# A change to a kernel

A Trainium2 kernel in raw Bass. Each change is traced through the code before it is run; then its result is given, and at the end why.

## The inputs

From the reference program:

~~~python
kernel_name = 'mk_decoder_postln_d1_seqx_r4_0be323'
~~~

The reference program's inputs, by name, type and shape:

~~~text
x: float32 [16, 256, 256]
ctx_1024: float32 [16, 256, 256]
L0_attn_A: float32 [256]
L0_attn_B: float32 [256, 256]
L0_attn_W: float32 [256, 256]
L0_attn_b: float32 [256]
L0_xattn_Wq: float32 [256, 256]
L0_xattn_bq: float32 [256]
L0_xattn_Wk: float32 [256, 256]
L0_xattn_bk: float32 [256]
L0_xattn_Wv: float32 [256, 256]
L0_xattn_bv: float32 [256]
L0_xattn_Wo: float32 [256, 256]
L0_xattn_bo: float32 [256]
L0_ffn_router_w1: float32 [256, 128]
L0_ffn_router_w2: float32 [128, 16]
L0_ffn_w1: float32 [16, 256, 512]
L0_ffn_w2: float32 [16, 256, 512]
L0_ffn_w3: float32 [16, 512, 256]
~~~

## The kernel

This version passes the check below. Parts that the changes do not touch are left out, as marked.

~~~python
from contextlib import ExitStack
import concourse.bass as bass
from concourse import mybir
F32 = mybir.dt.float32
F32R = mybir.dt.float32r
U32 = mybir.dt.uint32
BF16 = mybir.dt.bfloat16
ALU = mybir.AluOpType
ACT = mybir.ActivationFunctionType
AX = mybir.AxisListType
P = 128
NB = 16
S = 256
D = 256
KT = D // P
TT = S // P
NH = 16
DH = D // NH
HG = 4
NG = NH // HG
# ... lines 21 to 27 stand in the diff
FF = 512
FT = FF // P
NC2 = NB // 2
EPS = 1e-5
MASKED = -4e9
BIG = 3e38
class Iter:
# ... lines 35 to 38 left out
    def lin(self, a, c):
        return self.j * (self.unit * a) + (a * self.r + c)
    def pairs(self, a, d):
        return self.j * (self.unit // 2 * a) + a * ((self.r + d) // 2 + 1)
    def batch(self, d):
        return not self.fixed or 0 <= self.i + d < NB
    def at_least(self, n):
        return not self.fixed or self.i >= n
def counts(value):
    return not isinstance(value, int) or value > 0
# ... lines 49 to 52 left out
def refine_deviation(pool, met, var, guess, tmp, rstd, chain, before, ready):
    met()
    pool.tensor_scalar(rstd, var, EPS, None, ALU.add)
    pool.tensor_tensor(tmp, guess, guess, ALU.mult).then_inc(chain, 1)
    pool.wait_ge(chain, before + 1)
    pool.tensor_tensor(tmp, tmp, rstd, ALU.mult).then_inc(chain, 1)
    pool.wait_ge(chain, before + 2)
    met()
    pool.tensor_scalar(tmp, tmp, -0.5, 1.5, ALU.mult, ALU.add).then_inc(chain, 1)
    pool.wait_ge(chain, before + 3)
    pool.tensor_tensor(rstd, guess, tmp, ALU.mult).then_inc(ready, 1)
def mixing(nc, dram, keep):
    with ExitStack() as ctx:
        def sb(name, *shape, dt=F32):
            return ctx.enter_context(nc.sbuf_tensor(name, [P, *shape], dt))
        def ps(name):
            return ctx.enter_context(nc.psum_tensor(name, [P, 512], F32))
        def sem(name):
            return ctx.enter_context(nc.semaphore(name))
# ... lines 72 to 75 left out
        wo = sb("wo", NG, D)
        rw1 = sb("rw1", KT, HID)
        cos, sin = sb("cos", S), sb("sin", S)
# ... lines 79 to 84 left out
        xin = [sb(f"xin{n}", TT, D) for n in range(2)]
        state = sb("state", KT, S)
        xb = sb("xb", TT, D)
        pre = {n: sb(f"pre_{n}", TT, D) for n in "YO"}
        stats, mv, rstd = ({n: sb(f"{name}_{n}", TT, *rest) for n in "YO"}
                           for name, rest in (("stats", (6,)), ("mv", (2,)), ("rstd", ())))
        log, guess, newton = ({n: sb(f"{name}_{n}", TT) for n in "YO"} for name in ("log", "guess", "newton"))
        x1 = [sb(f"x1_{n}", TT, D) for n in range(4)]
# ... lines 93 to 99 stand in the diff
        q_stack = [sb(f"q_stack{n}", 2, NH // 2, S, dt=F32R) for n in range(2)]
        k_stack = [sb(f"k_stack{n}", NH // 2, S, dt=F32R) for n in range(2)]
        vp = [sb(f"vp{n}", TT, NH, 2 * DH) for n in range(2)]
        scored = [sb(f"scored{n}", TT, SPAN) for n in range(2)]
        nmax = [sb(f"nmax{n}", 32) for n in range(NG)]
        nmaxT = [sb(f"nmaxT{n}", P, dt=F32R) for n in range(2)]
        probsT = [sb(f"probsT{n}", HG, 2, SPAN) for n in range(2)]
# ... lines 107 to 110 left out
        attnT = [sb(f"attnT{n}", NG, S) for n in range(2)]
# ... lines 112 to 116 left out
        attn = [ps(f"attn{n}") for n in range(2)]
        dve_met, pool_met, sp_met = sem("dve_met"), sem("pool_met"), sem("sp_met")
        const_in = {n: sem(f"const_{n}") for n in ("wb", "ww", "wq", "wk", "wv", "wo", "rw1", "rope", "band", "ident",
                                                   "columns", "b_mix", "bv")}
        wo_zeroed, bf_ready = sem("wo_zeroed"), sem("bf_ready")
# ... lines 122 to 128 stand in the diff
        ln_chain, log_chain, guess_ready, newton_chain, rstd_ready = (
            {n: sem(f"{name}_{n}") for n in "YO"}
            for name in ("ln_chain", "log_chain", "guess_ready", "newton_chain", "rstd_ready"))
        x1_ready, x2_ready, x2_kept = sem("x1_ready"), sem("x2_ready"), sem("x2_kept")
        rope_chain = sem("rope_chain")
        rot_chain, rot_ready, turned, high_ready, low_ready, stacked = (
            [sem(f"{name}_{x}") for x in "kq"]
            for name in ("rot_chain", "rot_ready", "turned", "high_ready", "low_ready", "stacked"))
        score_ready, scored_ready = sem("score_ready"), sem("scored_ready")
        nmax_turned, nmax_kept, nmax_in = sem("nmax_turned"), sem("nmax_kept"), sem("nmax_in")
        scoreT_ready, probs_ready = sem("scoreT_ready"), sem("probs_ready")
        attn_ready, attnT_ready = sem("attn_ready"), sem("attnT_ready")
        sums_ready, sums_log_ready, rough_ready = sem("sums_ready"), sem("sums_log_ready"), sem("rough_ready")
        inverse_chain, inverse_ready = sem("inverse_chain"), sem("inverse_ready")
        weight = lambda name: dram[name].rearrange("(k p) n -> p k n", p=P)
        wo_rows = dram["WoT"].rearrange("(g q d) n -> q d g n", g=NG, q=HG)
        FIXED = 4 + 2 + NG
        PARTS = (("high", "high", "low"), ("high", "low", "high"))
        STACK_DMAS = 2 * 3
        block = ctx.enter_context(nc.Block())
        DELAY = {"U": -2, "Y": -2, "X": -1, "K": -1, "Q": -1, "V": -1, "O": 2, "OX": 2, "R": 2}
        def uses(it, name, before=0):
            return it.lin(1, 1 - DELAY[name] - before)
        def there(it, name):
            return it.batch(-DELAY[name])
        def bank(name):
            return work[0 if name in ORDER[0] else 1]
        def earlier(it, name):
            names = ORDER[0] if name in ORDER[0] else ORDER[1]
# ... lines 158 to 162 left out
            return None, 0
        def group(t, lag):
            return (t - lag) // HG
        def has(it, n):
            return it.batch(0) if n >= 0 else it.batch(-1)
# ... lines 168 to 175 stand in the diff
            load_x(0, 0)
            sp.dma_start(ww[:], weight("mix_WT")).then_inc(const_in["ww"], 16)
            load_c(0, 0)
            sp.dma_start(wk[:], weight("WkT")).then_inc(const_in["wk"], 16)
            sp.dma_start(cos[:], dram["cos"]).then_inc(const_in["rope"], 16)
            sp.dma_start(sin[:], dram["sin"]).then_inc(const_in["rope"], 16)
            sp.dma_start(wq[:], weight("WqT")).then_inc(const_in["wq"], 16)
            load_x(1, 1)
            sp.dma_start(wv[:], weight("WvT")).then_inc(const_in["wv"], 16)
            sp.wait_ge(wo_zeroed, 1)
            for q in range(HG):
                sp.dma_start(wo[32 * q:32 * q + DH, :, :], wo_rows[q]).then_inc(const_in["wo"], 16)
            sp.dma_start(wo[DH:DH + 1, 0, :], dram["bo"].partition_broadcast(1)).then_inc(const_in["wo"], 16)
            sp.dma_start(rw1[:], weight("rw1")).then_inc(const_in["rw1"], 16)
            sp.wait_ge(fixed_set, FIXED)
            def met():
                sp.sem_inc(sp_met, 1)
            def maxima(it, g):
                if has(it, g):
                    sp.wait_ge(nmax_kept, it.lin(NG, g + 1))
                    met()
                    par = (it.r + (g < 0)) % 2
                    f = 2 * (g % NG)
# ... lines 199 to 221 stand in the diff
                        met()
                        sp.wait_ge(xb_ready, it.lin(1, 1))
# ... lines 224 to 242 stand in the diff
                for r in (2, 3, 4, 5):
                    step(Iter(j, r, 4))
            for i in (14, 15, 16, 17):
                step(Iter(0, i, 4))
            sp.wait_ge(x2_kept, 16 * NB + 1)
        @block.gpsimd
        def _(pool):
            nc.gpsimd.memset(wo[:], 0.0).then_inc(wo_zeroed, 1)
            for n in range(2):
# ... lines 252 to 264 stand in the diff
                                        ALU.subtract).then_inc(low_ready[which], 1)
            def inverse_deviation(it, n):
                pool.wait_ge(guess_ready[n], uses(it, n))
                refine_deviation(pool, met, mv[n][:, :, 1], guess[n][:], newton[n][:], rstd[n][:],
                                 newton_chain[n], it.lin(3, -3 * DELAY[n]), rstd_ready[n])
            def inverse_sums(it, g):
                b = g % 2
                pool.wait_ge(rough_ready, it.lin(NG, g + 1))
                nc.gpsimd.tensor_tensor(inverse[b][:], sums[b][:], rough[b][:], ALU.mult).then_inc(inverse_chain, 1)
                pool.wait_ge(inverse_chain, it.lin(2 * NG, 2 * g + 1))
                met()
                nc.gpsimd.tensor_scalar(inverse[b][:], inverse[b][:], -1.0, 2.0, ALU.mult, ALU.add).then_inc(inverse_chain, 1)
                pool.wait_ge(inverse_chain, it.lin(2 * NG, 2 * g + 2))
                nc.gpsimd.tensor_tensor(inverse[b][:], inverse[b][:], rough[b][:], ALU.mult).then_inc(inverse_ready, 1)
            def step(it):
# ... lines 280 to 300 stand in the diff
                    if not it.at_least(-1):
                        pool.wait_ge(const_in["b_mix"], 16)
                    else:
# ... lines 304 to 309 stand in the diff
                    inverse_sums(it, -1)
            for i in (-2, -1, 0, 1):
                step(Iter(0, i, 4))
            with pool.Fori(0, 3) as j:
# ... lines 314 to 318 left out
        def _(pe):
            def first_use(it, name, const, n=1):
                if it.fixed and it.i == DELAY[name]:
                    pe.wait_ge(const_in[const], 16 * n)
            def begin(it, name):
                other, before = earlier(it, name)
                if other is not None:
                    pe.wait_ge(freed[other], uses(it, other, before) + FREED_EARLY.get(other, 0))
                return bank(name)
            def heads(it, t):
                if it.batch(0):
                    par = it.r % 2
                    if counts(it.lin(NH, t - 1)):
                        pe.wait_ge(scored_ready, it.lin(NH, t - 1))
                    if t == 0:
                        for s in stacked:
                            pe.wait_ge(s, it.lin(16 * STACK_DMAS, 16 * STACK_DMAS))
                    for q in range(TT):
                        mm = nc.tensor.matmul(score[t % 2][:, q * SPAN:(q + 1) * SPAN],
                                              q_stack[par][0:TOP, t % 2, t // 2, q * P:(q + 1) * P],
                                              k_stack[par][0:TOP, t // 2, q * FIRST:q * FIRST + SPAN], start=True, stop=True)
                    mm.then_inc(score_ready, 1)
            def turn_maxima(it, t):
                g = group(t, 5)
                if has(it, g):
                    pe.wait_ge(scored_ready, it.lin(NH, HG * (g + 1)))
                    if counts(it.lin(NG, g - 3)):
                        pe.wait_ge(attnT_ready, it.lin(NG, g - 3))
                    nc.tensor.transpose(attn[g % 2][0:32, S:S + P], nmax[g % NG][:], ident[:]).then_inc(nmax_turned, 1)
            def turned_heads(it, t):
                u = t - LAG
                if has(it, u):
                    par = (it.r + (u < 0)) % 2
                    g, v = u // HG, u % NH
                    if counts(it.lin(NH, u - 1)):
                        pe.wait_ge(probs_ready, it.lin(NH, u - 1))
                    if u % HG == 0:
                        pe.wait_ge(nmax_in, it.lin(32 * NG, 32 * (g + 1)))
                    f, k = v // 2, v % 2
                    out = scoreT[v % 2][:, 0:2 * SPAN]
                    nc.tensor.matmul(out, ident_bf[:], band_bf[:, k, :].unsqueeze(1).to_broadcast([P, 2, SPAN]),
                                     start=True, stop=False)
                    nc.tensor.matmul(out, k_stack[par][0:TOP + 1, f, k * P:(k + 1) * P],
# ... lines 362 to 368 stand in the diff
                    pe.wait_ge(freed["V"], it.lin(1, 1 if g >= 0 else 0))
                    if has(it, g + 2):
                        pe.wait_ge(nmax_kept, it.lin(NG, g + 3))
                    else:
                        pe.wait_ge(attnT_ready, it.lin(NG, g - 1))
                    for k in range(TT):
                        for q in range(HG):
                            mm = nc.tensor.matmul(attn[g % 2][32 * q:32 * q + 32, k * FIRST:k * FIRST + SPAN],
                                                  vp[vpar][:, k, HG * (g % NG) + q, :],
# ... lines 378 to 380 left out
            def project(it, name, w, x, turned_x=False):
                out = begin(it, name)
                for n in range(TT):
                    for k in range(KT):
                        cols = slice(n * P, (n + 1) * P)
# ... lines 386 to 394 left out
            def step(it):
                fill = it.fixed and it.i == -1
                for t in range(NH):
                    heads(it, t)
# ... lines 399 to 405 stand in the diff
                        pe.wait_ge(c_in[(it.r + 1) % 2], it.pairs(16, 1))
                        project(it, "K", wk, cT[(it.r + 1) % 2])
                    if t == 0 and there(it, "X"):
                        first_use(it, "X", "ident")
                        pe.wait_ge(x1_ready, it.lin(1, 2))
                        transposed(it, "X", x1[(it.r + 1) % 4])
                    if t == 3 and there(it, "Q"):
# ... lines 413 to 420 stand in the diff
                        for g in range(NG):
                            mm = nc.tensor.matmul(bank("O")[:, n * D:(n + 1) * D], attnT[it.r % 2][:, g, n * P:(n + 1) * P],
# ... lines 423 to 440 stand in the diff
                        pe.wait_ge(freed["OX"], uses(it, "OX") + FREED_EARLY["OX"])
                        w = begin(it, "R")
                        for k in range(KT):
                            mm = nc.tensor.matmul(w[:, 0:S], rw1[:, k, :], x2T[:, k, :],
                                                  start=(k == 0), stop=(k == KT - 1))
                        mm.then_inc(ready["R"], 1)
            for i in (-2, -1):
                step(Iter(0, i, 4))
            pe.wait_ge(bf_ready, 2)
            for i in (0, 1):
# ... lines 451 to 457 stand in the diff
                    step(Iter(j, r, 4))
            for i in (14, 15, 16, 17):
                step(Iter(0, i, 4))
        @block.scalar
        def _(act):
            act.dma_start(acol[:], dram["mix_A"]).then_inc(const_in["columns"], 16)
            act.dma_start(bq[:], dram["bq"]).then_inc(const_in["columns"], 16)
            act.dma_start(bk[:], dram["bk"]).then_inc(const_in["columns"], 16)
            act.dma_start(b_mix[:], dram["mix_b"].partition_broadcast(P)).then_inc(const_in["b_mix"], 16)
            act.dma_start(ident[:], dram["ident"]).then_inc(const_in["ident"], 16)
            act.dma_start(band[:], dram["band"].rearrange("(t p) k -> p t k", p=P)).then_inc(const_in["band"], 16)
            act.dma_start(bv[:], dram["bv"].partition_broadcast(P)).then_inc(const_in["bv"], 16)
            act.wait_ge(const_in["columns"], 48)
            act.sem_inc(x2_kept, 1)
            for name, n in FREED_EARLY.items():
                act.sem_inc(freed[name], n)
            act.preload_act_table_set("natural_log_exp_and_others")
            def exponentials(it, t):
                u = t - LAG
                if has(it, u):
                    g = u // HG
                    act.wait_ge(scoreT_ready, it.lin(NH, u + 1))
                    if counts(it.lin(NG, g - 1)):
                        act.wait_ge(attn_ready, it.lin(NG, g - 1))
                    nc.scalar.activation(probsT[g % 2][:, u % HG, :, :].rearrange("p a s -> p (a s)"),
# ... lines 483 to 496 stand in the diff
                    act.wait_ge(sums_log_ready, it.lin(NG, g + 1))
                    nc.scalar.activation(rough[g % 2][:], sums_log[:], ACT.Exp, scale=-1.0).then_inc(rough_ready, 1)
            def estimate(it, n):
                act.wait_ge(ln_chain[n], it.lin(2, 2 - 2 * DELAY[n]))
                estimate_deviation(act, mv[n][:, :, 1], log[n][:], guess[n][:], log_chain[n], it.lin(1, -DELAY[n]), guess_ready[n])
            def biased(it, which):
                name, bias = "KQ"[which], (bk, bq)[which]
                act.wait_ge(ready[name], uses(it, name))
                if it.at_least(0):
                    act.wait_ge(low_ready[which], it.lin(1, 1))
                for k in range(KT):
                    a = nc.scalar.activation(raw[which][:, k, :], bank(name)[:, k * S:(k + 1) * S],
                                             ACT.Identity, bias=bias[:, k:k + 1])
                a.then_inc(freed[name], 1)
            def heighten(it, which):
                act.wait_ge(turned[which], it.lin(1, 2))
                if it.at_least(0):
                    act.wait_ge(stacked[which], it.lin(16 * STACK_DMAS, 16 * STACK_DMAS))
                nc.scalar.copy(high[which][:], raw[which][:]).then_inc(high_ready[which], 1)
            def columns(it, name, out):
                act.wait_ge(ready[name], uses(it, name))
                nc.scalar.copy(out[:].rearrange("p k s -> p (k s)"), bank(name)[:]).then_inc(freed[name], 1)
# ... lines 519 to 544 stand in the diff
                        nc.scalar.copy(r1[:, bass.ds(it.lin(S, -2 * S), S)], bank("R")[:, 0:S]).then_inc(freed["R"], 1)
            for i in (-2, -1, 0, 1):
                step(Iter(0, i, 4))
            with act.Fori(0, 3) as j:
                for r in (2, 3, 4, 5):
# ... lines 550 to 553 left out
        def _(dve):
            for n in range(2):
                nc.vector.memset(vp[n][:], 1.0).then_inc(fixed_set, 1)
                nc.vector.memset(k_stack[n][TOP:P].bitcast(F32), 1.0).then_inc(fixed_set, 1)
            for n in range(NG):
                nc.vector.memset(nmax[n][:], 0.0).then_inc(fixed_set, 1)
            dve.wait_ge(const_in["columns"], 48)
            def met():
                dve.sem_inc(dve_met, 1)
            turn = [d ^ 4 for d in range(32)]
            sums_from = [DH + d % DH for d in range(32)]
            def maxima(it, t):
                if it.batch(0):
                    g = t // HG
                    if it.fixed and it.i == 0 and t == 0:
                        dve.wait_ge(fixed_set, FIXED)
                    dve.wait_ge(score_ready, it.lin(NH, t + 1))
                    if t % HG == 0 and it.at_least(1):
                        dve.wait_ge(nmax_turned, it.lin(NG, g - 3))
                    met()
                    for q in range(TT):
                        col = HG * (t % 2) + 2 * (t // 2 % 2) + q
                        op = nc.vector.tensor_tensor_reduce(
                            scored[t % 2][:, q, :], score[t % 2][:, q * SPAN:(q + 1) * SPAN], band[:, q, :],
                            -1.0, BIG, ALU.add, ALU.min, nmax[g][:, col:col + 1])
                    op.then_inc(scored_ready, 1)
            def statistics(it, n, added):
                dve.wait_ge(ready[n], uses(it, n))
                nc.vector.tensor_tensor(pre[n][:].rearrange("p t d -> p (t d)"), bank(n)[:],
                                        added[:].rearrange("p t d -> p (t d)"), ALU.add).then_inc(freed[n], 1)
                dve.wait_ge(freed[n], uses(it, n))
# ... lines 585 to 588 left out
                met()
# ... lines 590 to 592 left out
            def normalise(it, n, out, done):
                dve.wait_ge(rstd_ready[n], uses(it, n))
                for t in range(TT):
                    op = nc.vector.tensor_scalar(out[:, t, :], pre[n][:, t, :], mv[n][:, t, 0:1], rstd[n][:, t:t + 1],
                                                 ALU.subtract, ALU.mult)
                op.then_inc(done, 1)
            def rotated(it, which):
                dve.wait_ge(freed["KQ"[which]], uses(it, "KQ"[which]))
                met()
                nc.vector.stream_shuffle(rot[which][:].rearrange("p k s -> p (k s)"),
                                         raw[which][:].rearrange("p k s -> p (k s)"), turn).then_inc(rot_chain[which], 1)
                dve.wait_ge(rot_chain[which], it.lin(1, 2))
                if not which and not it.at_least(0):
                    dve.wait_ge(const_in["rope"], 32)
                nc.vector.tensor_tensor(rot[which][:], rot[which][:], sin[:].unsqueeze(1).to_broadcast([P, KT, S]),
                                        ALU.mult).then_inc(rot_ready[which], 1)
# ... lines 609 to 621 stand in the diff
                    if t == 3 and there(it, "K"):
# ... lines 623 to 640 stand in the diff
                        for const in ("ident", "band"):
# ... lines 642 to 648 stand in the diff
                        if not it.at_least(0):
                            dve.wait_ge(const_in["bv"], 16)
                            dve.wait_ge(fixed_set, FIXED)
                        for k in range(TT):
                            op = nc.vector.tensor_tensor(vp[(it.r + 1) % 2][:, k, :, 0:DH],
# ... lines 654 to 660 stand in the diff
            with dve.Fori(0, 3) as j:
                for r in (2, 3, 4, 5):
                    step(Iter(j, r, 4))
            for i in (14, 15, 16, 17):
                step(Iter(0, i, 4))
def routing(nc, dram, keep):
    G = NB * NE // P
    GB = NB // G
    with ExitStack() as ctx:
        def sb(name, *shape, dt=F32):
            return ctx.enter_context(nc.sbuf_tensor(name, [P, *shape], dt))
        def sem(name):
            return ctx.enter_context(nc.semaphore(name))
# ... lines 674 to 686 left out
        turned = [ctx.enter_context(nc.psum_tensor(f"turnedr{n}", [P, 512], F32)) for n in range(2 * G)]
        rw2_in, zeroed, placed, silu_done = sem("rw2_in"), sem("zeroed"), sem("placed"), sem("silu_done")
        logits_ready, nmax_ready, exp_done = sem("logits_ready"), sem("nmax_ready"), sem("exp_done")
        chain, picked, rows_turned = sem("chain"), sem("picked"), sem("rows_turned")
        acc_set = sem("acc_set")
        block = ctx.enter_context(nc.Block())
        @block.sync
        def _(sp):
            sp.dma_start(rw2[:], dram["rw2"]).then_inc(rw2_in, 16)
            sp.dma_start(row_base[:], dram["row_base"]).then_inc(rw2_in, 16)
            sp.dma_start(slot_base[:], dram["slot_base"]).then_inc(rw2_in, 16)
            for c in range(NC2):
                sp.dma_start(dram["acc"][c], dram["x2"][c * 2 * S:(c + 1) * 2 * S, :]).then_inc(acc_set, 16)
# ... lines 700 to 718 left out
        def _(pe):
# ... lines 720 to 728 left out
            for g in range(G):
                for n, src in enumerate((token, weight)):
                    nc.tensor.transpose(turned[2 * g + n][:, 0:P], src[g][:].rearrange("p a s -> p (a s)"),
                                        ident[:]).then_inc(rows_turned, 1)
        @block.vector
        def _(dve):
# ... lines 735 to 743 left out
            nc.vector.tensor_scalar(nmax[:], nmax[:], -1.0, None, ALU.mult).then_inc(nmax_ready, 1)
# ... lines 745 to 782 left out
def experts(nc, dram, keep):
    CB = NC2 // 2
    W = CB * P
    with ExitStack() as ctx:
        def sb(name, *shape, dt=F32):
            return ctx.enter_context(nc.sbuf_tensor(name, [P, *shape], dt))
        def ps(name):
            return ctx.enter_context(nc.psum_tensor(name, [P, 512], F32))
        def sem(name):
            return ctx.enter_context(nc.semaphore(name))
        ident, row_of, slot_of, weight_of = keep["ident"], keep["row_of"], keep["slot_of"], keep["weight_of"]
        SHAPES = ((KT, FF), (KT, FF), (FT, D))
        raw = [sb(f"raw{n}", *shape) for n, shape in enumerate(SHAPES)]
# ... lines 796 to 799 left out
        rows = sb("rows", NC2, D)
# ... lines 801 to 815 left out
        raw_in, w_hi_ready, w_lo_ready = sem("raw_in"), sem("w_hi_ready"), sem("w_lo_ready")
        rows_taken, slots_taken, pool_met = sem("rows_taken"), sem("slots_taken"), sem("pool_met3")
        rows_in = [sem(f"rows_in{n}") for n in range(2)]
        rows_turned, xT_hi_ready, xT_lo_ready = sem("rows_turned3"), sem("xT_hi_ready"), sem("xT_lo_ready")
        product_ready, gate_ready, hidden_ready = sem("product_ready"), sem("gate_ready"), sem("hidden_ready")
        h_hi_ready, h_lo_ready = sem("h_hi_ready"), sem("h_lo_ready")
        y_ready, y_scaled = sem("y_ready"), sem("y_scaled")
        added = [sem(f"added{c}") for c in range(NC2)]
        last_in = [sem(f"last_in{c}") for c in range(NC2)]
        log_chain, guess_ready, newton_chain = sem("log_chain3"), sem("guess_ready3"), sem("newton_chain3")
        ln, rstd_ready, ln_done, out_done = sem("ln"), sem("rstd_ready3"), sem("ln_done"), sem("out_done")
# ... lines 827 to 836 left out
        def _(sp):
            def load(it):
                if it.at_least(1):
                    sp.wait_ge(w_lo_ready, it.lin(3, 0))
                for n, name in enumerate(("w1", "w2", "w3")):
                    src = dram[name][bass.ds(it.i, 1)].rearrange("o (k p) f -> p (o k) f", p=P)
                    sp.dma_start(raw[n][:], src).then_inc(raw_in, 16)
            all_experts(sp, load)
            for c in range(NC2):
                sp.wait_ge(added[c], 16 * NE)
                sp.dma_start(last[:, c, :, :], dram["acc"][c].rearrange("(t p) d -> p t d", p=P)).then_inc(last_in[c], 16)
# ... lines 848 to 853 left out
        def _(pool):
            def gather(it, h):
                par = it.r % 2
# ... lines 857 to 859 left out
                for m in range(CB):
                    c = CB * h + m
                    nc.gpsimd.indirect_dma_start(
                        rows[:, c, :], None, dram["x2"],
                        bass.IndirectOffsetOnAxis(ap=rows_now[par][:, c:c + 1], axis=0)).then_inc(rows_in[h], 16)
# ... lines 865 to 869 left out
            def scatter(it, h):
                for m in range(CB):
# ... lines 872 to 876 left out
                    nc.gpsimd.indirect_dma_start(
                        dram["acc"][c], bass.IndirectOffsetOnAxis(ap=slots_now[it.r % 2][:, c:c + 1], axis=0),
                        y[m][:], None, compute_op=ALU.add).then_inc(added[c], 16)
# ... lines 880 to 903 left out
        def _(pe):
# ... lines 905 to 920 left out
            def up(it, h):
                par = it.r % 2
# ... lines 923 to 934 left out
            def down(it, h):
                par = it.r % 2
# ... lines 937 to 959 left out
        def _(act):
            def split_weights(it):
                par = it.r % 2
# ... lines 963 to 965 left out
                for n in range(3):
                    nc.scalar.copy(w_hi[par][n][:], raw[n][:]).then_inc(w_hi_ready, 1)
# ... lines 968 to 1018 left out
        def _(dve):
            def split_weights(it):
                par = it.r % 2
                for n in range(3):
                    dve.wait_ge(w_hi_ready, it.lin(3, n + 1))
                    nc.vector.tensor_tensor(w_lo[par][n][:], raw[n][:], w_hi[par][n][:], ALU.subtract).then_inc(w_lo_ready, 1)
# ... lines 1025 to 1033 left out
            def multiply(it, h):
                for f in range(FT):
# ... lines 1036 to 1038 left out
                    nc.vector.tensor_tensor(hidden[f % 2][:], gate[f % 2][:], value_bank[f % 2][:],
                                            ALU.mult).then_inc(hidden_ready, 1)
# ... lines 1041 to 1073 left out
def program(nc, dram):
    with ExitStack() as ctx:
        def sb(name, *shape):
            return ctx.enter_context(nc.sbuf_tensor(name, [P, *shape], F32))
# ... lines 1078 to 1086 left out
def kernel(**inputs):
# ... lines 1088 to 1104 left out
    rows = np.arange(P)
# ... lines 1106 to 1117 left out
    dram = {k: nc.dram_tensor(f"in_{k}", v.shape, F32, kind="ExternalInput").ap() for k, v in arrays.items()}
    dram["x2"] = nc.dram_tensor("x2_rows", (NB * S, D), F32, kind="Internal").ap()
    dram["acc"] = [nc.dram_tensor(f"acc_rows{c}", (2 * S, D), F32, kind="Internal").ap() for c in range(NC2)]
    dram["out"] = nc.dram_tensor("out_0", (NB, S, D), F32, kind="ExternalOutput").ap()
# ... lines 1122 to 1124 left out
~~~

## The check

Each version is built for the chip and then run in the instruction-level simulator with its race detector on. The run must end, and the outputs must be finite and agree with the reference within bounds. A version can fail by a data race, a semaphore race, a deadlock, NaN or inf, wrong values, a read of memory that it has not written, or a refusal by the build. The simulator fills memory that was never written with NaN and refuses most reads of bytes that still belong to an earlier tile.

## Change 1, to the kernel above

~~~diff
--- before.py
+++ after.py
@@ -21,7 +21,7 @@
 WINDOW = 50
 SPAN = P + WINDOW
 FIRST = P - WINDOW
-LAG = 10
+LAG = 9
 HID = 128
 NE = 16
 CAP = 64
@@ -93,7 +93,7 @@
         x1T = sb("x1T", KT, S)
         raw = [sb("raw_k", KT, S), sb("raw_q", KT, S)]
         rot = [sb("rot_k", KT, S), sb("rot_q", KT, S)]
-        rope = sb("rope", KT, S)
+        rope = [sb("rope_k", KT, S), sb("rope_q", KT, S)]
         high, low = ([sb(f"{name}_{x}", KT, S, dt=F32R) for x in "kq"] for name in ("high", "low"))
         STACK = 3 * DH
         TOP = 2 * STACK
@@ -122,7 +122,7 @@
         x_in = [sem(f"x_in{n}") for n in range(2)]
         c_in = [sem(f"c_in{n}") for n in range(2)]
         fixed_set = sem("fixed_set")
-        ORDER = (("X", "Q", "U", "OX"), ("K", "O", "Y", "V", "R"))
+        ORDER = (("X", "Q", "U", "Y", "OX"), ("K", "O", "V", "R"))
         ready, freed = ({n: sem(f"{what}_{n}") for names in ORDER for n in names} for what in ("ready", "freed"))
         FREED_EARLY = {"OX": 1, "R": 1}
         xb_ready = sem("xb_ready")
@@ -168,8 +168,8 @@
         @block.sync
         def _(sp):
             def load_x(par, b):
+                sp.dma_start(xin[par][:], dram["x"][b].rearrange("(t p) d -> p t d", p=P)).then_inc(x_in[par], 16)
                 sp.dma_start(xT[par][:], dram["xT"][b].rearrange("(k p) s -> p k s", p=P)).then_inc(x_in[par], 16)
-                sp.dma_start(xin[par][:], dram["x"][b].rearrange("(t p) d -> p t d", p=P)).then_inc(x_in[par], 16)
             def load_c(par, b):
                 sp.dma_start(cT[par][:], dram["cT"][b].rearrange("(k p) s -> p k s", p=P)).then_inc(c_in[par], 16)
             sp.dma_start(wb[:], weight("mix_BT")).then_inc(const_in["wb"], 16)
@@ -199,23 +199,20 @@
                     for a in range(2):
                         sp.dma_start(q_stack[par][TOP:TOP + 1, a, f:f + 2, :].bitcast(F32),
                                      nmaxT[g % 2][HG * a:HG * a + HG, :].bitcast(F32)).then_inc(nmax_in, 16)
-            def stack(it, which):
+            def stack(it, which, kind):
+                part, landed = (high, high_ready) if kind == "high" else (low, low_ready)
                 par = (it.r + 1) % 2
-                if it.at_least(1):
-                    sp.wait_ge(scoreT_ready, it.lin(NH, 0))
-                for kind, part, landed in (("high", high, high_ready), ("low", low, low_ready)):
-                    sp.wait_ge(landed[which], it.lin(1, 2))
-                    met()
-                    for c in range(3):
-                        if PARTS[which][c] == kind:
-                            for a in range(2):
-                                rows = slice(STACK * a + DH * c, STACK * a + DH * c + DH)
-                                dst = q_stack[par][rows, a] if which else k_stack[par][rows]
-                                src = part[which][64 * a:64 * a + 64].rearrange("p f s -> p (f s)")
-                                sp.dma_start(dst.rearrange("d (k f) s -> d k (f s)", f=KT).bitcast(F32),
-                                             src.bitcast(F32)).then_inc(stacked[which], 16)
+                sp.wait_ge(landed[which], it.lin(1, 2))
+                met()
+                for c in range(3):
+                    if PARTS[which][c] == kind:
+                        for a in range(2):
+                            rows = slice(STACK * a + DH * c, STACK * a + DH * c + DH)
+                            dst = q_stack[par][rows, a] if which else k_stack[par][rows]
+                            src = part[which][64 * a:64 * a + 64].rearrange("p f s -> p (f s)")
+                            sp.dma_start(dst.rearrange("d (k f) s -> d k (f s)", f=KT).bitcast(F32),
+                                         src.bitcast(F32)).then_inc(stacked[which], 16)
             def step(it):
-                maxima(it, -1)
                 if it.batch(2):
                     if it.at_least(0):
                         sp.wait_ge(ready["V"], uses(it, "V", 1))
@@ -224,19 +221,24 @@
                         met()
                         load_x(it.r % 2, it.lin(1, 2))
                     load_c(it.r % 2, it.lin(1, 2))
+                maxima(it, -1)
                 maxima(it, 0)
                 if there(it, "K"):
-                    stack(it, 0)
+                    if it.at_least(1):
+                        sp.wait_ge(scoreT_ready, it.lin(NH, 0))
+                    stack(it, 0, "high")
                 maxima(it, 1)
                 if there(it, "Q"):
-                    stack(it, 1)
+                    stack(it, 0, "low")
+                    stack(it, 1, "high")
+                    stack(it, 1, "low")
+                maxima(it, 2)
                 if there(it, "O"):
                     sp.wait_ge(x2_ready, it.lin(1, -1))
                     sp.wait_ge(ready["OX"], uses(it, "OX"))
                     met()
                     sp.dma_start(dram["x2"][bass.ds(it.lin(S, -2 * S), S), :].rearrange("(t p) d -> p t d", p=P),
                                  x2cur[:]).then_inc(x2_kept, 16)
-                maxima(it, 2)
             for i in (-1, 0, 1):
                 step(Iter(0, i, 4))
             with sp.Fori(0, 3) as j:
@@ -252,13 +254,14 @@
                 nc.gpsimd.memset(q_stack[n][:].bitcast(F32), 0.0).then_inc(fixed_set, 1)
             def met():
                 pool.sem_inc(pool_met, 1)
+            def cosine(it, which):
+                pool.wait_ge(freed["KQ"[which]], uses(it, "KQ"[which]))
+                nc.gpsimd.tensor_tensor(rope[which][:], raw[which][:], cos[:].unsqueeze(1).to_broadcast([P, KT, S]),
+                                        ALU.mult).then_inc(rope_chain, 1)
             def rotate(it, which):
-                pool.wait_ge(freed["KQ"[which]], uses(it, "KQ"[which]))
-                nc.gpsimd.tensor_tensor(rope[:], raw[which][:], cos[:].unsqueeze(1).to_broadcast([P, KT, S]),
-                                        ALU.mult).then_inc(rope_chain, 1)
                 pool.wait_ge(rope_chain, it.lin(2, 3 + which))
                 pool.wait_ge(rot_ready[which], it.lin(1, 2))
-                nc.gpsimd.tensor_tensor(raw[which][:], rope[:], rot[which][:], ALU.add).then_inc(turned[which], 1)
+                nc.gpsimd.tensor_tensor(raw[which][:], rope[which][:], rot[which][:], ALU.add).then_inc(turned[which], 1)
             def lower(it, which):
                 pool.wait_ge(high_ready[which], it.lin(1, 2))
                 nc.gpsimd.tensor_tensor(low[which][:], raw[which][:], high[which][:].bitcast(F32),
@@ -280,21 +283,6 @@
                 behind = it.batch(-1)
                 if behind:
                     inverse_sums(it, -4)
-                if there(it, "K"):
-                    if not it.at_least(0):
-                        pool.wait_ge(const_in["rope"], 32)
-                    rotate(it, 0)
-                if behind:
-                    inverse_sums(it, -3)
-                if there(it, "Q"):
-                    lower(it, 0)
-                    rotate(it, 1)
-                if there(it, "O"):
-                    inverse_deviation(it, "O")
-                if behind:
-                    inverse_sums(it, -2)
-                if there(it, "Q"):
-                    lower(it, 1)
                 if there(it, "U"):
                     par = it.r % 2
                     pool.wait_ge(x_in[par], it.pairs(32, 2))
@@ -304,6 +292,22 @@
                         pool.wait_ge(x1_ready, it.lin(1, 2))
                     nc.gpsimd.tensor_tensor(xb[:], xin[par][:], b_mix[:].unsqueeze(1).to_broadcast([P, TT, D]),
                                             ALU.add).then_inc(xb_ready, 1)
+                if there(it, "K"):
+                    if not it.at_least(0):
+                        pool.wait_ge(const_in["rope"], 32)
+                    cosine(it, 0)
+                    rotate(it, 0)
+                    cosine(it, 1)
+                if behind:
+                    inverse_sums(it, -3)
+                if there(it, "Q"):
+                    rotate(it, 1)
+                    lower(it, 0)
+                    lower(it, 1)
+                if behind:
+                    inverse_sums(it, -2)
+                if there(it, "O"):
+                    inverse_deviation(it, "O")
                 if there(it, "Y"):
                     inverse_deviation(it, "Y")
                 if behind:
@@ -362,7 +366,7 @@
                                      q_stack[par][0:TOP + 1, :, f, k * FIRST:k * FIRST + SPAN],
                                      start=False, stop=True).then_inc(scoreT_ready, 1)
             def gather(it, t):
-                g = group(t, 15)
+                g = group(t, 14)
                 if has(it, g):
                     vpar = (it.r + (g < 0)) % 2
                     pe.wait_ge(probs_ready, it.lin(NH, HG * (g + 1)))
@@ -399,7 +403,7 @@
                     if t in (1, 5, 9, 13):
                         turn_maxima(it, t)
                     turned_heads(it, t)
-                    if t in (3, 7, 11, 15):
+                    if t in (2, 6, 10, 14):
                         gather(it, t)
                     if t == (0 if fill else 1) and there(it, "K"):
                         first_use(it, "K", "wk")
@@ -413,8 +417,8 @@
                         first_use(it, "Q", "wq")
                         pe.wait_ge(freed["X"], uses(it, "X"))
                         project(it, "Q", wq, x1T)
-                    if t in (4, 5) and there(it, "O"):
-                        n = t - 4
+                    if t in (4, 7) and there(it, "O"):
+                        n = (t - 4) // 3
                         if n == 0:
                             begin(it, "O")
                             pe.wait_ge(attnT_ready, it.lin(NG, -NG))
@@ -423,18 +427,18 @@
                                                   wo[:, g, :], start=(g == 0), stop=(g == NG - 1))
                         if n == TT - 1:
                             mm.then_inc(ready["O"], 1)
-                    if t == 8 and there(it, "U"):
+                    if t == 5 and there(it, "U"):
                         first_use(it, "U", "wb")
                         pe.wait_ge(x_in[it.r % 2], it.pairs(32, 2))
                         project(it, "U", wb, xT[it.r % 2])
-                    if t == 10 and there(it, "Y"):
+                    if t == 8 and there(it, "Y"):
                         first_use(it, "Y", "ww")
                         pe.wait_ge(freed["U"], uses(it, "U"))
                         project(it, "Y", ww, state, turned_x=True)
-                    if t == 12 and there(it, "OX"):
+                    if t == 13 and there(it, "OX"):
                         pe.wait_ge(x2_ready, it.lin(1, -1))
                         transposed(it, "OX", x2cur)
-                    if t == 13 and there(it, "V"):
+                    if t == 11 and there(it, "V"):
                         first_use(it, "V", "wv")
                         project(it, "V", wv, cT[(it.r + 1) % 2], turned_x=True)
                     if t == 15 and there(it, "R"):
@@ -451,7 +455,7 @@
                 step(Iter(0, i, 4))
             pe.wait_ge(const_in["wo"], 16 * (HG + 1))
             pe.wait_ge(const_in["rw1"], 16)
-            pe.wait_ge(freed["U"], 4)
+            pe.wait_ge(freed["Y"], 4)
             pe.wait_ge(freed["V"], 3)
             with pe.Fori(0, 3) as j:
                 for r in (2, 3, 4, 5):
@@ -483,14 +487,14 @@
                                          scoreT[u % 2][:, 0:2 * SPAN], ACT.Exp,
                                          scale=1.0 / DH ** 0.5).then_inc(probs_ready, 1)
             def keep_maxima(it, t):
-                g = group(t, 6)
+                g = group(t, 5)
                 if has(it, g):
                     act.wait_ge(nmax_turned, it.lin(NG, g + 1))
                     if counts(it.lin(32 * NG, 32 * (g - 1))):
                         act.wait_ge(nmax_in, it.lin(32 * NG, 32 * (g - 1)))
                     nc.scalar.copy(nmaxT[g % 2][0:2 * HG, :], attn[g % 2][0:2 * HG, S:S + P]).then_inc(nmax_kept, 1)
             def invert_sums(it, t):
-                g = group(t, 17)
+                g = group(t, 16)
                 if has(it, g):
                     act.wait_ge(sums_ready, it.lin(NG, g + 1))
                     nc.scalar.activation(sums_log[:], sums[g % 2][:], ACT.Ln).then_inc(sums_log_ready, 1)
@@ -519,26 +523,26 @@
             def step(it):
                 fill = it.fixed and it.i == -1
                 for t in range(NH):
+                    if t in (1, 5, 9, 13):
+                        keep_maxima(it, t)
                     exponentials(it, t)
-                    if t in (2, 6, 10, 14):
-                        keep_maxima(it, t)
                     if t == (1 if fill else 2) and there(it, "K"):
                         biased(it, 0)
                     if t == 1 and there(it, "X"):
                         columns(it, "X", x1T)
-                    if t in (1, 5, 9, 13):
+                    if t in (0, 4, 8, 12):
                         invert_sums(it, t)
                     if t == 4 and there(it, "Q"):
                         biased(it, 1)
-                    if t == 6 and there(it, "K"):
+                    if t == 5 and there(it, "K"):
                         heighten(it, 0)
-                    if t == 8 and there(it, "O"):
+                    if t == 9 and there(it, "O"):
                         estimate(it, "O")
-                    if t == 10 and there(it, "Q"):
+                    if t == 7 and there(it, "Q"):
                         heighten(it, 1)
-                    if t == 13 and there(it, "OX"):
+                    if t == 14 and there(it, "OX"):
                         columns(it, "OX", x2T)
-                    if t == 14 and there(it, "Y"):
+                    if t == 10 and there(it, "Y"):
                         estimate(it, "Y")
                     if t == 15 and there(it, "R"):
                         act.wait_ge(ready["R"], uses(it, "R"))
@@ -609,13 +613,13 @@
             def step(it):
                 for t in range(NH):
                     maxima(it, t)
-                    if t % 4 == 0 and it.batch(-1):
-                        g = group(t, 16)
+                    if t % 4 == 3 and has(it, group(t, 15)):
+                        g = group(t, 15)
                         dve.wait_ge(attn_ready, it.lin(NG, g + 1))
                         met()
                         nc.vector.stream_shuffle(sums[g % 2][:], attn[g % 2][:, 0:S], sums_from).then_inc(sums_ready, 1)
-                    if t % 4 == 3 and it.batch(-1):
-                        g = group(t, 19)
+                    if t % 4 == 2 and it.batch(-1):
+                        g = group(t, 18)
                         dve.wait_ge(inverse_ready, it.lin(NG, g + 1))
                         nc.vector.tensor_tensor(attnT[(it.r + 1) % 2][:, g % NG, :], attn[g % 2][:, 0:S], inverse[g % 2][:],
                                                 ALU.mult).then_inc(attnT_ready, 1)
@@ -623,18 +627,18 @@
                         rotated(it, 0)
                     if t == 5 and there(it, "Q"):
                         rotated(it, 1)
-                    if t == 6 and there(it, "O"):
+                    if t == 8 and there(it, "O"):
                         statistics(it, "O", x1[(it.r - 2) % 4])
-                    if t == 9 and there(it, "U"):
+                    if t == 6 and there(it, "U"):
                         dve.wait_ge(ready["U"], uses(it, "U"))
                         for k in range(KT):
                             op = nc.vector.tensor_tensor_scan(state[:, k, :], acol[:, k:k + 1].to_broadcast([P, S]),
                                                               bank("U")[:, k * S:(k + 1) * S], 0.0, ALU.mult, ALU.add)
                         op.then_inc(freed["U"], 1)
-                    if t == 10 and there(it, "O"):
+                    if t == 11 and there(it, "O"):
                         dve.wait_ge(x2_kept, it.lin(16, -31))
                         normalise(it, "O", x2cur, x2_ready)
-                    if t == 12 and there(it, "Y"):
+                    if t == 9 and there(it, "Y"):
                         dve.wait_ge(xb_ready, it.lin(1, 3))
                         statistics(it, "Y", xb)
                     if it.fixed and it.i == -2 and t == 14:
@@ -642,7 +646,7 @@
                             dve.wait_ge(const_in[const], 16)
                         nc.vector.tensor_copy(ident_bf[:], ident[:]).then_inc(bf_ready, 1)
                         nc.vector.tensor_copy(band_bf[:], band[:]).then_inc(bf_ready, 1)
-                    if t == 14 and there(it, "V"):
+                    if t == 12 and there(it, "V"):
                         dve.wait_ge(ready["V"], uses(it, "V"))
                         if it.at_least(1):
                             dve.wait_ge(attn_ready, it.lin(NG, 0))
@@ -654,7 +658,7 @@
                                                          bank("V")[:, k * D:(k + 1) * D].rearrange("p (h d) -> p h d", d=DH),
                                                          bv[:].rearrange("p (h d) -> p h d", d=DH), ALU.add)
                         op.then_inc(freed["V"], 1)
-                    if t == 15 and there(it, "Y"):
+                    if t == 13 and there(it, "Y"):
                         normalise(it, "Y", x1[(it.r + 2) % 4], x1_ready)
             for i in (-2, -1, 0, 1):
                 step(Iter(0, i, 4))
~~~

### Trace

1. The hunks, in order.
 - `LAG` goes from 10 to 9.
 - `rope` becomes two tensors.
 - `ORDER` moves Y into the `work[0]` list.
 - `load_x` swaps its two DMAs.
 - SP: `stack` is split by kind, its `scoreT_ready` wait moves out, and the `maxima` calls and the x2 store are reordered.
 - Pool: `cosine` is split from `rotate`, and the `xb` add moves up.
 - PE: `gather` lag is 14 and runs at t=2,6,10,14. O runs at 4 and 7, U 5, Y 8, V 11, OX 13. The pre-loop wait is on `freed["Y"]`.
 - ACT: `keep_maxima` lag is 5, runs at t=1,5,9,13 and stands before `exponentials`. `invert_sums` lag is 16, and the other calls move.
 - DVE: shuffles run at t%4==3, `attnT` at t%4==2, and the other calls move.

2. `rope`. Who orders the chain? Pool issues cosine 0, then `rope_chain >= 2i+3`, rotate 0, cosine 1, and later `>= 2i+4`. At i=-1 these are 1 and 2. Cosine 1 is issued only after rotate 0's wait, so the counts are unambiguous. `rope[which]` is rewritten after `freed["KQ"[which]]`. That follows `low_ready`, which follows `turned`, so the old read is over. Both tensors are written before they are read. The growth is 2 KiB per partition.

3. Work banks. `work[0]` runs X at 0, Q 3, U 5, Y 8, OX 13. `work[1]` runs K 1, O 4 to 7, V 11, R 15. Both match `ORDER`. O's second half at t=7 uses `start` on other columns of its bank. The first half's sum is already complete, and start clears bits rather than data, as the Trainium skill's PSUM page says. Before the loop, `freed["Y"] >= 4` covers Y's uses at steps -2 to 1, the last on `work[0]`. The body of `earlier` is left out.

4. `load_x` and `xb`. Both DMAs count on `x_in`, and every wait takes multiples of 32, so the swap is harmless. Pool's `xb` at step i waits `x1_ready >= i+2`, which DVE gives at t=13 of step i-1. That comes after the Y statistics of that step read `xb`. Pool's part in that increment, `inverse_deviation(it, "Y")`, precedes the wait. No cycle.

5. Gather and sums. At t=2, g=(2-14)//4=-3 needs exponentials up to u=-9, which ACT does at t=0. At t=14, g=0 needs u=3, done at t=12. For its bank, g=0 waits `nmax_kept >= 4i+3`, and group 2 is turned and kept at t=13. DVE does attnT(-4) at t=2, shuffle(-3) at t=3, attnT(-3) at t=6. The shuffle at t=15 takes g=0 under `has`, so batch 15's group 0 is covered at i=15 and i=16 adds none. The old interleaving of `sums` and `inverse` survives.

6. `vp` and `x1`. DVE rewrites `vp` for batch i+1 after `attn_ready >= 4i`, and the gather of g=-1 is at t=10. `x1[(r+2)%4]` equals `x1[(r-2)%4]`, but statistics O (t=8) waits on its own `freed` before normalise Y (t=13) writes. Both close.

7. Stacks. At step i the high K stack waits `scoreT_ready >= 16i`, so batch i-1's last turned head (t=8) is over. The low K and both Q stacks follow on SP's in-order issue and inherit that wait. `heighten` still waits `stacked >= 96(i+1)` before overwriting `high`. No cycle appears: SP needs ACT t=5, then t=9, then Pool's `lower(1)`, then ACT t=13. PE needs maxima(2) only at the next t=1.

8. `nmax_in`. Each `maxima(g)` issues two DMAs, adding 32 to one shared semaphore. PE waits `nmax_in >= 32*(g+1)` (plus 128i) at the first head of group g, u=4g. Can group g+1's increments be in flight while that wait is pending? SP issues maxima(g+1) after `nmax_kept` reaches g+2, that is, after ACT's keep(g+1).
 - Old: keep(g+1) stood at t=4g+10, after `exponentials(it, t)` with u=t-10=4g. That exponential waits `scoreT_ready` for u=4g, whose matmul follows PE's `nmax_in` wait. So group g had landed before g+1 was issued.
 - New: keep(g+1) stands at t=4g+9, before `exponentials` of u=t-9=4g. Only u=4g-1, from group g-1, is known. PE's `turn_maxima(it, t)` also precedes `turned_heads(it, t)` in that iteration, so `nmax_turned` does not hold it back.

9. Does another wait close step 8? Take i=1. PE at t=5 turns group 0 (`nmax_turned` 5), then waits `nmax_in >= 128` for group -1. ACT at t=5 does keep(0) after `nmax_turned >= 5` and `nmax_in >= 32*(4-1)=96`, which covers groups through -2. SP has issued maxima(-1) and next executes maxima(0), which waits only `nmax_kept >= 5`. Nothing between them waits for the 32 increments of group -1. PE's other waits before the turn, `scored_ready` and `attnT_ready >= 1`, concern other groups. So four DMAs can be in flight on one semaphore, and 128 can be reached from 96 by a mixture of both groups' increments.

10. Earlier still: step i=0. maxima(0) issues its two DMAs, SP does the high K stack (no `scoreT_ready` wait at i=0), then maxima(1) waits `nmax_kept >= 2`. ACT's keep(1) at t=9 has `32*(g-1)=0`, so `counts` drops its `nmax_in` wait. PE's wait for 32 at u=0, t=9, follows turn(1). The K stack waits `high_ready` and never `nmax_in`. No edge orders the landing of group 0 before group 1's issue. Elapsed time probably separates them, but nothing enforces it.

11. Does SP's queue order save it? The Trainium skill's DMA page says completion is not FIFO per issuing engine, and that two DMAs in flight on one semaphore can satisfy a wait before the first has fully landed. So the order of issue does not close it. The consequence would be a read of row TOP of `q_stack` before its write.

12. Weighing. Banks, sums, stacks, rope and deadlock paths close. The fault is the lost edge from exponential u=4g to keep(g+1), leaving PE's `nmax_in` wait open to the next group's increments. It is present in the dependency graph from the first batch, whatever the timing. The same gap implies a possible data race on row TOP, but the wait is the direct object. The forecast is a semaphore race on `nmax_in`.

Verdict before the run: it fails with a semaphore race (chance of passing: 17 in 100).

### Result

The version failed with a semaphore race.

~~~text
SemaphoreRace: SP (I-112) increments semaphore 172:nmax_in from 32 to 48 and is not ordered after PE (I-1409)'s wait for it >= 32, which can be met by SP (I-102) (incremented it to 16), SP (I-103) (incremented it to 32) and also by SP (I-103) (incremented it to 32) and this update: on hardware the wait may pass after either.
~~~

## Trying a fix

Steps 8 and 10 found it. PE's I-1409 is the `nmax_in >= 32` wait for group 0, met by SP's I-102 and I-103. I-112 (32 to 48) belongs to `maxima(it, 1)`, released by `keep_maxima` ahead of `exponentials`. Putting `exponentials` first restores the lost edge.

~~~diff
--- before.py
+++ after.py
@@ -524,7 +524,7 @@
                 fill = it.fixed and it.i == -1
                 for t in range(NH):
+                    exponentials(it, t)
                     if t in (1, 5, 9, 13):
                         keep_maxima(it, t)
-                    exponentials(it, t)
                     if t == (1 if fill else 2) and there(it, "K"):
                         biased(it, 0)
~~~

At t=4g+9 the exponential of head 4g waits for a matmul behind PE's `nmax_in` wait, and `keep_maxima` for group g+1 now follows it. The same edge covers ACT's own `nmax_in` wait. No count or allocation changes. No deadlock appears: head 4g needs only group g's DMAs, released by an earlier keep. The rest of the large reordering, never run past this message, could still hide a second fault. Chance of passing: 83 in 100.

The patched version passed the check.

The run confirms that the check passes with `exponentials` back before `keep_maxima`; the patched version was not run on a chip. The patch cures the fault by ordering, with `nmax_in` still one shared semaphore. It gives up one part of the change: ACT's copy of the maxima can no longer go ahead of the same iteration's exponential. `LAG = 9` and the copy's lag of 5 stay. No other printed place needs mending.

## Why change 1 failed

The deciding rule is the message's: an increment that can help meet a wait must be ordered after that wait, or after the increments that the wait counted. Before the change this order came from ACT's own sequence: the exponential of u=4g stood before the copy that releases group g+1's DMAs, and it follows PE's wait for group g.

A chip could be harmed: the Trainium skill's DMA page says that completion is not FIFO per issuing engine, and that two DMAs in flight on one semaphore can pass the wait early. PE could then read row `TOP` before it lands.

The trace in hindsight. The forecast was right, by the real cause. Step 8 decided it, by comparing the copy's place after the exponential of u=4g with its new place before it; step 10 found the exact case, group 1 against the wait for 32.

Step 9 holds as well: at i=1 the count before group -1 lands is 32*(4*1-1)=96, so one increment from group -1 and one from group 0 can make 128. `scored_ready >= 16+4` is group 0's and `attnT_ready >= 1` is group -4's, so neither says anything of group -1's landing.

Step 3 left `earlier` unseen. The result settles the `nmax_in` doubt; the patched version's pass supports the other closures in the simulator only. The gap behind the possible race on row `TOP` in step 12 is closed there, since group g+1's DMAs are issued only after PE has passed its wait for group g.

To carry over. When a software-pipelined stage moves earlier by a slot or past its neighbour, recheck every semaphore whose next increments were ordered after a wait, or after the increments that the wait counted, only through that stage's old position.
